# A change to a kernel

A Trainium2 kernel in raw Bass. Each change is traced through the code before it is run; then its result is given, and at the end why.

## The inputs

From the reference program:

~~~python
kernel_name = 'mk_adj_preln_d2_adj_r2_5f3689'
~~~

The reference program's inputs, by name, type and shape:

~~~text
x: float32 [4096, 128]
adj: float32 [4096, 4096]
L0_gnn_weight: float32 [128, 128]
L0_gnn_bias: float32 [128]
L1_gnn_context: float32 [4096, 256]
L1_gnn_W_common: float32 [128, 256]
L1_gnn_w_left: float32 [128]
L1_gnn_b_left: float32 []
L1_gnn_w_right: float32 [128]
L1_gnn_b_right: float32 []
~~~

## The kernel

This version passes the check below. Parts that the changes do not touch are left out, as marked.

~~~python
import math
from contextlib import ExitStack
import concourse.bass as bass
from concourse import mybir
F32 = mybir.dt.float32
F16 = mybir.dt.float16
BF16 = mybir.dt.bfloat16
I8 = mybir.dt.int8
ALU = mybir.AluOpType
ACT = mybir.ActivationFunctionType
AX_X = mybir.AxisListType.X
RMAX = bass.bass_isa.ReduceOp.max
P = 128
Q = 32
NQ = P // Q
L = 4
CH = L * P
XSLOTS = 4
HB = 2
HALVES = L // HB
TSLOTS = 4
XT_AHEAD = 4
BESIDE = 8
MIN_NORM2 = 1e-30
MAX_NORM = 1.0 - 1e-5
ARTANH_RIM = 6.103033822758835
ARTANH_CLIP = 1.0 - 1e-7
LN_EPS = 1e-5
SLOPE = 0.2
SCALE = 4096.0
class Steps:
    def __init__(self, eng, sem, base=0):
        self.eng, self.sem, self.base, self.n = eng, sem, base, 0
    def __call__(self, ins):
        self.n += 1
        ins.then_inc(self.sem, 1)
        self.eng.wait_ge(self.sem, self.base + self.n)
def bass_two_graph_layers(nc, x, adj, weight, bias, context, w_common, w_left, b_left, w_right, b_right, out):
    N, D = x.shape
    C = context.shape[1]
    NK = N // P
    NC = N // CH
    TH = NC * HALVES
    GW = 2 * D + 2
    assert D == P and NC % 2 == 0 and NC >= 4 and w_common.shape == (P, C)
    with ExitStack() as ctx:
        def sb(name, shape, dt):
            return ctx.enter_context(nc.sbuf_tensor(name, shape, dt))
        def sem(name):
            return ctx.enter_context(nc.semaphore(name))
        mask = sb("mask", [P, NC, NK, CH], I8)
        h2_room = sb("h2_room", [P, NK * D * 4], I8)
        phase_1_bytes = NK * D * 4 + XSLOTS * CH * L * 4 + TSLOTS * CH * 4
        phase_2_bytes = 2 * NK * GW * 2 + 3 * 2 * L * CH * 2
        room = sb("room", [P, max(phase_1_bytes, phase_2_bytes) + CH * 4], I8)
        relu_u = sb("relu_u", [P, L, D], F32)
        xk = sb("xk", [P, L, D], F32)
        ident = sb("ident", [P, P], F32)
        r_col = sb("r_col", [P, NK], F32)
        factors = sb("factors", [P, 4, NK], F32)
        a_col, b_col, s1_col, s0_col = (factors[:, n, :] for n in range(4))
        post = sb("post", [P, 64], F32)
        stats = sb("stats", [P, L, 6], F32)
        mv = sb("mv", [P, L, 2], F32)
        powers = sb("powers", [P, 2 * L], F32)
        euler = sb("euler", [P, 1], F32)
        constants = sb("constants", [P, 3], F32)
        def view(tensor, offset, shape, dt):
            size = {F32: 4, F16: 2, BF16: 2}[dt]
            n = 1
            for s in shape:
                n *= s
            v = tensor[:, offset:offset + n * size].bitcast(dt)
            if len(shape) == 2:
                v = v.rearrange("p (a b) -> p a b", a=shape[0])
            if len(shape) == 3:
                v = v.rearrange("p (a b c) -> p a b c", a=shape[0], b=shape[1])
            return v
        o = 0
        xt = view(room, o, [NK, D], F32)
        o += NK * D * 4
        loaded = view(room, o, [XSLOTS, L * NQ, L * Q], F32)
        o += XSLOTS * CH * L * 4
        turned = view(room, o, [TSLOTS, CH], F32)
        o = room.shape[1] - CH * 4
        support_T = view(room, o, [CH], F32)
        o = 0
        G = [None, None]
        for w in (0, 1):
            G[w] = view(room, o, [NK, GW], F16)
            o += NK * GW * 2
        pos, neg = [], []
        for slots in (pos, neg):
            for _ in range(3):
                slots.append(view(room, o, [L, CH], BF16))
                o += L * CH * 2
        nl_even = support_T
        h2 = view(h2_room, 0, [NK, D], F32)
        o = 0
        summed = view(h2_room, o, [L, GW], F32)
        o += L * GW * 4
        neg_part = view(h2_room, o, [2, GW], F32)
        o += 2 * GW * 4
        y = view(h2_room, o, [L, D], F32)
        o += L * D * 4
        x1k = view(h2_room, o, [L, D], F32)
        nl = [nl_even, relu_u[:].rearrange("p l d -> p (l d)")]
        scratch = mask[:, :, :, :].rearrange("p c k i -> p (c k i)")
        place = [NC * NK * CH]
        for n, slots in enumerate((pos, neg, pos, neg)):
            slots.append(view(scratch, n * L * CH * 2, [L, CH], BF16))
        def tmp(shape):
            n = 4
            for d in shape:
                n *= d
            place[0] -= n
            assert place[0] >= NK * CH
            return view(scratch, place[0], shape, F32)
        cx, v_rows, w_wide, lr, extreme = tmp([NK, C]), tmp([2, C]), tmp([2, P]), tmp([2, NK]), tmp([NK])
        neg_l, wlr, Wc = tmp([NK]), tmp([4]), tmp([C])
        x_in, h, mx = tmp([NK, D]), tmp([NK, D]), tmp([NK, D + 1])
        W_in, WT, b_colv, hb_colv = tmp([D]), tmp([D + 1]), tmp([1]), tmp([1])
        bias_b, hb, b_sq = tmp([D]), tmp([D]), tmp([D])
        hT, fb = tmp([2, L * P]), tmp([XT_AHEAD, D])
        stats0, mv0 = tmp([NK, 6]), tmp([NK, 2])
        sv, table_cells = tmp([26, NK]), tmp([5])
        products = x_in.rearrange("p k d -> p (k d)")[:, 0:BESIDE * C].rearrange("p (k c) -> p k c", c=C)
        ps = ctx.enter_context(nc.psum_tensor("ps", [P, 8, 512], F32))
        acc = [ps[:, 0, :], ps[:, 1, :]]
        support, sq1, sq2 = (ps[:, n, :].rearrange("p (l d) -> p l d", l=L) for n in (5, 6, 7))
        ps_hT = [ps[:, 0, :], ps[:, 1, :]]
        ps_mx = [ps[:, n:n + 2, 0:2 * (D + 1)].rearrange("p n (a d) -> p n a d", a=2) for n in (2, 6)]
        ps_v, ps_W = ps[:, 4, :], ps[:, 5, 0:P + 1]
        nl_dram = nc.dram_tensor("neg_left", (NK, P), F32, kind="Internal").ap()
        weights_in, context_weights_in = sem("weights_in"), sem("context_weights_in")
        x_in_sem, cx_in = [sem(f"x_loaded_{l}") for l in range(L)], [sem(f"context_loaded_{l}") for l in range(L)]
        zeroed, ident_made, powers_made = sem("ident_zeroed"), sem("ident_made"), sem("powers_made")
        adj_in = [sem(f"adj_loaded_{s}") for s in range(XSLOTS)]
        block_turned, block_multiplied, half_signed = sem("block_turned"), sem("block_multiplied"), sem("half_signed")
        dve_step, pool_step, weight_heads, weights_summed = (sem("dve_step"), sem("pool_step"), sem("weight_heads"),
                                                            sem("weights_summed"))
# ... lines 142 to 151 left out
        v_made, v_copied = sem("v_made"), sem("v_copied")
        beside_step, rmax_all, nl_stored, factors_ready = (sem("beside_step"), sem("rmax_all"), sem("nl_stored"),
                                                           sem("factors_ready"))
        support_copied, support_turned = sem("support_copied"), sem("support_turned")
        relu_ready, u_squared, relu_squared = sem("relu_ready"), sem("u_squared"), sem("relu_squared")
        sums_ready, norms_ready = sem("sums_ready"), sem("norms_ready")
# ... lines 158 to 171 left out
        def nodes(t):
            return t.rearrange("(s b l q) d -> s b q l d", b=NQ, l=L, q=Q)
        x_n, out_n = nodes(x), nodes(out)
        x_l, cx_l = (t.rearrange("(s b l q) d -> l b q s d", b=NQ, l=L, q=Q) for t in (x, context))
        adj_n = adj.rearrange("(s r p) (g b j) -> s g b p r j", r=CH // Q, p=Q, b=NQ, j=L * Q)
        def pick(view_, c):
            if isinstance(c, int):
                return view_[c]
            v = view_[bass.ds(c, 1)]
            names = "abdefg"[:len(v.shape) - 1]
            return v.rearrange(f"z {' '.join(names)} -> (z {names[0]}) {' '.join(names[1:])}")
        def chunked(eng, chunk):
            chunk(0, 0)
            chunk(1, 1)
            with eng.Fori(1, NC // 2) as pair:
                chunk(pair * 2, 0)
                chunk(pair * 2 + 1, 1)
        def cols(t, start, n):
            return t[:, start:start + n] if isinstance(start, int) else t[:, bass.ds(start, n)]
        def nl_count(c, parity):
            if isinstance(c, int):
                return 16 * (c // 2 + 1)
            return c * 8 + (8 if parity else 16)
        def slot(c, g):
            return g % 3 if isinstance(c, int) and c == 0 else (3, 4, 0, 1)[g % 4]
        def by_l(t, l, j=None):
            v = t.rearrange("p (s l) d -> p l s d", l=L)[:, l]
            return v if j is None else v[:, j * L:(j + 1) * L]
        def cols_l(t, l, j=None):
            v = t.rearrange("p (s l) -> p l s", l=L)[:, l]
            return v if j is None else v[:, j * L:(j + 1) * L]
        groups = [(u // 2, u % 2, [L * s + u // 2 for s in range(L * (u % 2), L * (u % 2) + L)])
                  for u in range(NK // L)]
        NG = len(groups)
        assert NK // L // 2 == L
        block = ctx.enter_context(nc.Block())
        @block.sync
        def _(sp):
            def load_nodes(t, src, into):
                for l in range(L):
                    for b in range(NQ):
                        sp.dma_start(by_l(t, l)[b * Q:(b + 1) * Q], src[l, b]).then_inc(into[l], 16)
            load_nodes(x_in, x_l, x_in_sem)
            def store_x1(p):
                sp.wait_ge(x1_ready, p + 1)
                os = pick(out_n, p)
                for b in range(NQ):
                    sp.dma_start(os[b], xk[b * Q:(b + 1) * Q]).then_inc(x1_stored, 16)
            def load_x(p):
                if not (isinstance(p, int) and p == 0):
                    sp.wait_ge(x1_stored, p * (16 * NQ))
                    sp.wait_ge(h2_ready, p)
                xs = pick(x_n, p)
                for b in range(NQ):
                    sp.dma_start(xk[b * Q:(b + 1) * Q], xs[b]).then_inc(xk_loaded, 16)
            def load(c, _):
                rows = pick(adj_n, c)
                for g in range(NC):
                    if not (isinstance(c, int) and c == 0 and g < XSLOTS):
                        sp.wait_ge(block_turned, c * NK + L * (g - XSLOTS + 1))
                    for b in range(NQ):
                        sp.dma_start(loaded[b * Q:(b + 1) * Q, g % XSLOTS], rows[g, b]).then_inc(
                            adj_in[g % XSLOTS], 16)
                    if isinstance(c, int) and c == 0 and g == XSLOTS - 1:
                        load_nodes(cx, cx_l, cx_in)
                    if g == 1 and not (isinstance(c, int) and c < 2):
                        store_x1(c - 2)
                    if g == 3 and not (isinstance(c, int) and c < 1):
                        load_x(c - 1)
            chunked(sp, load)
            store_x1(NC - 2)
            load_x(NC - 1)
            def neg_left_row(c, parity):
                sp.dma_start(nl[parity], (nl_dram[c * L:(c + 1) * L] if isinstance(c, int) else
                                          nl_dram[bass.ds(c * L, L)]).rearrange("(a l) p -> a (l p)", a=1)
                             .broadcast_to([P, CH])).then_inc(nl_loaded[parity], 16)
            def rows_out(p):
                os = pick(out_n, p)
                for b in range(NQ):
                    sp.dma_start(x1k[b * Q:(b + 1) * Q], os[b]).then_inc(x1_loaded, 16)
                sp.wait_ge(y_ready, p + 1)
                for b in range(NQ):
                    sp.dma_start(os[b], y[b * Q:(b + 1) * Q]).then_inc(out_stored, 16)
            def chunk_of_phase_2(c, parity):
                sp.wait_ge(parts_ready, c * NC - NC)
                neg_left_row(c, parity)
                rows_out(c - 2)
            sp.wait_ge(nl_stored, 16)
            sp.wait_ge(block_multiplied, NC * NK)
            sp.wait_ge(half_signed, NC * TH)
            sp.wait_ge(support_turned, NC)
            neg_left_row(0, 0)
            store_x1(NC - 1)
            neg_left_row(1, 1)
            sp.wait_ge(x1_stored, NC * 16 * NQ)
            sp.wait_ge(rest_ready, NK)
            sp.wait_ge(rest0_ready, NC)
            with sp.Fori(1, NC // 2) as pair:
                chunk_of_phase_2(pair * 2, 0)
                chunk_of_phase_2(pair * 2 + 1, 1)
            rows_out(NC - 2)
            rows_out(NC - 1)
            sp.wait_ge(out_stored, NC * 16 * NQ)
        @block.gpsimd
        def _(pool):
            nc.gpsimd.memset(euler[:], math.e)
            for n, value in enumerate((SLOPE, SCALE, 0.0)):
                nc.gpsimd.memset(constants[:, n:n + 1], value)
            nc.gpsimd.memset(powers[:, 0:L], -0.5)
            nc.gpsimd.memset(powers[:, L:2 * L], 0.5).then_inc(powers_made, 1)
            nc.gpsimd.memset(ident[:], 0.0).then_inc(zeroed, 1)
            pool.wait_ge(zeroed, 1)
            nc.gpsimd.affine_select(out=ident[:], in_=ident[:], compare_op=ALU.not_equal, fill=1.0, base=0,
                                    pattern=[[-1, P]], channel_multiplier=1).then_inc(ident_made, 1)
            pool.dma_start(Wc, w_common).then_inc(context_weights_in, 16)
            for n, w in enumerate((w_left, w_right)):
                pool.dma_start(wlr[:, n:n + 1], w.rearrange("(d a) -> d a", a=1)).then_inc(context_weights_in, 16)
            for n, w in enumerate((b_left, b_right)):
                pool.dma_start(wlr[:, 2 + n:3 + n], w.broadcast_to([P, 1])).then_inc(context_weights_in, 16)
            pool.wait_ge(powers_made, 1)
            inv_root, root = (powers[:, n:n + 1] for n in (0, L))
            def power(dst, src, exponent):
                n = src.shape[1]
                return nc.gpsimd.tensor_tensor(dst, src, exponent.broadcast_to([P, n]), ALU.pow)
            pool.wait_ge(bias_summed, 1)
            power(post[:, 1:2], post[:, 0:1], root)
            power(post[:, 3:4], post[:, 0:1], inv_root).then_inc(bias_powers, 1)
            for l in range(L):
# ... lines 300 to 316 left out
            def left_or_right(w, part):
# ... lines 318 to 326 left out
                while n:
                    dst = products[:, :, 0:n] if n > 1 else lr[:, w, ks].unsqueeze(2)
                    side(nc.gpsimd.tensor_tensor(dst, products[:, :, 0:n], products[:, :, n:2 * n], ALU.add))
                    n //= 2
            def sums_and_rows():
                side(tt(r_col[:], lr[:, 1, :], wlr[:, 3:4].broadcast_to([P, NK]), ALU.add))
                side(tt(lr[:, 0, :], lr[:, 0, :], wlr[:, 2:3].broadcast_to([P, NK]), ALU.add))
                side(tt(neg_l, constants[:, 2:3].broadcast_to([P, NK]), lr[:, 0, :], ALU.subtract))
                pool.dma_start(nl_dram.rearrange("k p -> p k"), neg_l, allow_slow_non_contiguous=True).then_inc(
                    nl_stored, 16)
            def largest():
                for k in range(1, NK):
                    so_far = r_col[:, 0:1] if k == 1 else extreme[:, k % 2:k % 2 + 1]
                    side(nc.gpsimd.tensor_scalar(extreme[:, 1 - k % 2:2 - k % 2], r_col[:, k:k + 1], so_far, None,
                                                 ALU.max))
                nc.gpsimd.partition_all_reduce(extreme[:, 2:3], extreme[:, NK % 2:NK % 2 + 1], P, RMAX).then_inc(rmax_all, 1)
                pool.wait_ge(rmax_all, 1)
            def exponents():
                R = extreme[:, 2:3].broadcast_to([P, NK])
                pool.wait_ge(nl_stored, 16)
                side(tt(a_col, lr[:, 0, :], R, ALU.add))
                side(tt(s1_col, r_col[:], R, ALU.subtract))
                side(tt(b_col, a_col, constants[:, 0:1].broadcast_to([P, NK]), ALU.mult))
                side(tt(s0_col, s1_col, constants[:, 0:1].broadcast_to([P, NK]), ALU.mult))
                nc.gpsimd.tensor_scalar(lr[:, 0, :], a_col, 0.0, None, ALU.max)
                side(nc.gpsimd.tensor_scalar(extreme, a_col, 0.0, SLOPE, ALU.min, ALU.mult))
                side(tt(lr[:, 0, :], lr[:, 0, :], extreme, ALU.add))
                side(tt(a_col, a_col, lr[:, 0, :], ALU.subtract))
                side(tt(b_col, b_col, lr[:, 0, :], ALU.subtract))
            def exponentials(n):
                two = factors[:, 2 * n:2 * n + 2, :].rearrange("p a k -> p (a k)")
                side(nc.gpsimd.tensor_tensor(two, euler[:].broadcast_to([P, 2 * NK]), two, ALU.pow))
                if n == 1:
                    nc.gpsimd.tensor_tensor(two, two, constants[:, 1:2].broadcast_to([P, 2 * NK]), ALU.mult).then_inc(
                        factors_ready, 1)
            parts = [(left_or_right, (w, part)) for w in range(2) for part in range(NK // BESIDE)]
            parts += [(sums_and_rows, ()), (largest, ()), (exponents, ()), (exponentials, (0,)),
                      (exponentials, (1,))]
            def beside(n=1):
                for _ in range(n):
                    if parts:
                        f, args = parts.pop(0)
                        f(*args)
            beside(4)
            def norms(p):
                pool.wait_ge(sums_ready, p + 1)
                nc.gpsimd.tensor_tensor(post[:, 8:16], post[:, 0:8], powers[:], ALU.pow).then_inc(norms_ready, 1)
            def inverse_std(p):
                pool.wait_ge(var_ready, p + 1)
                nc.gpsimd.tensor_tensor(post[:, 48:52], post[:, 40:44], powers[:, 0:L], ALU.pow).then_inc(std_ready, 1)
            for p in range(5):
                norms(p)
                if p < 4:
                    beside()
                inverse_std(p)
                beside()
            with pool.Fori(5, NC - 1) as p:
                norms(p)
                inverse_std(p)
            pool.wait_ge(weight_cols, 1)
            for g in range(NC):
                ks, place_of = (slice(n * L, n * L + L) for n in (g, (g - 1) % NC))
                scaled, head, rest = h2[:, place_of, :], G[0][:, ks, 0:D], G[0][:, ks, D:2 * D]
                pool.wait_ge(h2_ready, g + 1)
                if g:
                    pool.wait_ge(rest_ready, g * L)
                nc.gpsimd.tensor_tensor(scaled, h2[:, ks, :], s0_col[:, ks].unsqueeze(2).broadcast_to([P, L, D]),
                                        ALU.mult).then_inc(rest0_scaled, 1)
                pool.wait_ge(rest0_scaled, g + 1)
                nc.gpsimd.tensor_copy(head, scaled).then_inc(head0_ready, 1)
                pool.wait_ge(head0_ready, g + 1)
                nc.gpsimd.tensor_tensor(rest, scaled, head, ALU.subtract).then_inc(rest0_ready, 1)
                if g == 2:
                    norms(NC - 1)
                if g == 5:
                    inverse_std(NC - 1)
            def last_steps(c, parity):
                step = Steps(pool, pool_step, c)
                pool.wait_ge(recip_ready, c + 1)
                if not (isinstance(c, int) and c == 0):
                    pool.wait_ge(out_stored, c * (16 * NQ))
                step(nc.gpsimd.tensor_tensor(y, summed[:, :, 0:D], summed[:, :, D:2 * D], ALU.add))
                ins = nc.gpsimd.tensor_tensor(y, y, post[:, 52:52 + L].unsqueeze(2).broadcast_to([P, L, D]), ALU.mult)
                ins.then_inc(summed_read, 1)
                pool.wait_ge(y_relu, c + 1)
                pool.wait_ge(x1_loaded, c * (16 * NQ) + 16 * NQ)
                nc.gpsimd.tensor_tensor(y, y, x1k, ALU.add).then_inc(y_ready, 1)
            chunked(pool, last_steps)
        @block.tensor
        def _(pe):
            pe.wait_ge(ident_made, 1)
            pe.wait_ge(weights_in, 16 * 3)
            pe.transpose(ps_W[:, 0:P], W_in, ident[:]).then_inc(small_turned, 1)
            pe.wait_ge(bias_ready, 1)
            pe.matmul(ps_W[:, P:P + 1], W_in, hb_colv, start=True, stop=True).then_inc(small_turned, 1)
            pe.wait_ge(wt_copied, 1)
            pe.wait_ge(w_widened, 1)
            for w in range(2):
                mm = pe.matmul(ps_v[:, w * C:(w + 1) * C], w_wide[:, w, :], Wc, start=True, stop=True)
            mm.then_inc(v_made, 1)
            for u in range(NG + 1):
                if u < NG:
                    pe.wait_ge(h_ready, L * (u + 1))
                    if u >= 2:
                        pe.wait_ge(hT_copied, u - 1)
                    for n, k in enumerate(groups[u][2]):
                        mm = pe.transpose(ps_hT[u % 2][:, n * P:(n + 1) * P], h[:, k, :], ident[:])
                    mm.then_inc(hT_turned, 1)
                if u >= 1:
# ... lines 436 to 443 left out
            def turn_support(p):
                pe.wait_ge(support_copied, p + 1)
                if not (isinstance(p, int) and p == 0):
                    pe.wait_ge(relu_ready, p)
                    pe.wait_ge(u_squared, p)
                for l in range(L):
                    mm = pe.transpose(support[:, l, :], support_T[:, l * P:(l + 1) * P], ident[:])
                mm.then_inc(support_turned, 1)
            def product(c, parity):
                number = isinstance(c, int)
                if not number or c >= 2:
                    pe.wait_ge(support_copied, c - 1)
                for k in range(NK):
                    pe.wait_ge(block_turned, c * NK + k + 1)
                    if number and c == 0:
                        pe.wait_ge(xt_ready, k + 1)
                    pe.matmul(acc[parity], xt[:, k, :], turned[:, k % TSLOTS, :],
                              start=(k == 0), stop=(k == NK - 1)).then_inc(block_multiplied, 1)
                    if k == 2 and not (number and c == 0):
                        turn_support(c - 1)
            chunked(pe, product)
            turn_support(NC - 1)
            def attend(c, parity):
                number = isinstance(c, int)
                for g in range(NC):
                    pe.wait_ge(parts_ready, c * NC + g + 1)
                    for t in range(L):
                        if g == 0 and not (number and c == 0):
                            pe.wait_ge(rows_taken, c * L + t - L + 1)
                        if g == 0 and number and c == 0:
                            if t == 0:
                                pe.wait_ge(weight_cols, 1)
                            if t == 2:
                                pe.wait_ge(sums_ready, NC)
                        for kk in range(L):
                            k = g * L + kk
                            if number and c == 0 and t == 0:
                                pe.wait_ge(rest_ready, k + 1)
                                pe.wait_ge(rest0_ready, g + 1)
                            for w, part in ((0, neg), (1, pos)):
                                mm = pe.matmul(ps[:, 2 * t + w, 0:GW], part[slot(c, g)][:, kk, t * P:(t + 1) * P],
                                               G[w][:, k, :], start=(k == 0), stop=(k == NK - 1))
                        if g == NC - 1:
                            mm.then_inc(rows_summed, 1)
                        elif t == L - 1:
                            mm.then_inc(parts_used, 1)
            chunked(pe, attend)
        @block.scalar
        def _(act):
# ... lines 493 to 499 left out
            def copy_hT(u):
                act.wait_ge(hT_turned, u + 1)
                if u >= 2:
                    act.wait_ge(mx_done, u - 1)
                nc.scalar.activation(hT[:, u % 2, :], ps_hT[u % 2], ACT.Copy).then_inc(hT_copied, 1)
            def copy_mx(u):
                l, j, ks = groups[u]
                act.wait_ge(mx_done, u + 1)
                nc.scalar.activation(by_l(mx, l, j).rearrange("p (n a) d -> p n a d", a=2), ps_mx[u % 2],
                                     ACT.Copy).then_inc(mx_copied, 1)
# ... lines 510 to 531 left out
            def bias_part(k):
                if k >= XT_AHEAD:
                    act.wait_ge(xt_ready, k - XT_AHEAD + 1)
                nc.scalar.activation(fb[:, k % XT_AHEAD, :], hb, ACT.Copy, scale=sv[:, 14, k:k + 1]).then_inc(
                    fb_ready, 1)
# ... lines 537 to 539 left out
            def post_steps(p):
                row = p * L
                def copy():
                    act.wait_ge(block_multiplied, p * NK + NK)
                    if not (isinstance(p, int) and p == 0):
                        act.wait_ge(support_turned, p)
                    nc.scalar.activation(support_T[:], acc_of[0], ACT.Copy).then_inc(support_copied, 1)
                def squares():
                    act.wait_ge(relu_ready, p + 1)
                    nc.scalar.activation(sq1, support, ACT.Square).then_inc(u_squared, 1)
                    nc.scalar.activation(sq2, relu_u[:], ACT.Square).then_inc(relu_squared, 1)
                def tanh():
                    act.wait_ge(shrunk_ready, p + 1)
                    nc.scalar.activation(post[:, 28:32], post[:, 24:28], ACT.Tanh).then_inc(tanh_ready, 1)
                def normed():
                    act.wait_ge(norm2_ready, p + 1)
                    if isinstance(p, int) and p == NC - 1:
                        act.wait_ge(rest0_ready, 1)
                    for l in range(L):
                        dst = (h2[:, row + l, :] if isinstance(p, int) else
                               h2[:, bass.ds(row + l, 1), :].rearrange("p o d -> p (o d)"))
                        ins = nc.scalar.activation(dst, xk[:, l, :], ACT.Relu, bias=post[:, 36 + l:37 + l],
                                                   scale=post[:, 48 + l:49 + l])
                    ins.then_inc(h2_ready, 1)
                return {0: copy, 4: squares, 9: tanh, 15: normed}
            acc_of = [None]
            def signs(c, parity):
                number = isinstance(c, int)
                acc_of[0] = acc[1 - parity]
                steps = {} if number and c == 0 else post_steps(c - 1)
                mc = mask[:, c] if number else mask[:, bass.ds(c, 1)].rearrange("p o k i -> p (o k) i")
                for half in range(TH):
                    act.wait_ge(block_turned, c * NK + HB * (half + 1))
                    slots = half % HALVES * HB
                    nc.scalar.activation(mc[:, half * HB:(half + 1) * HB, :], turned[:, slots:slots + HB, :],
                                         ACT.Sign).then_inc(half_signed, 1)
                    if number and c == 0:
                        for k in range(XT_AHEAD + half * HB, min(NK, XT_AHEAD + (half + 1) * HB)):
                            bias_part(k)
                    if half in steps:
                        steps[half]()
            chunked(act, signs)
            acc_of[0] = acc[1]
            last = post_steps(NC - 1)
            last[0]()
            act.wait_ge(half_signed, NC * TH)
            def edges(c, parity):
                number = isinstance(c, int)
                mc = mask[:, c] if number else mask[:, bass.ds(c, 1)].rearrange("p o k i -> p (o k) i")
                for g in range(NC):
                    if number and c == 0:
                        act.wait_ge(h2_ready, g + 1)
                        for k in range(g * L, g * L + L):
                            nc.scalar.activation(G[1][:, k, 0:D], h2[:, k, :], ACT.Copy,
                                                 scale=s1_col[:, k:k + 1]).then_inc(head_ready, 1)
                    if number and c == 0:
                        if g >= 3:
                            act.wait_ge(parts_used, g - 2)
                    elif number and c == 1 and g < 2:
                        act.wait_ge(edges_ready, NC)
                    elif g == 3:
                        act.wait_ge(rows_summed, c * L)
                    else:
                        act.wait_ge(parts_used, c * (NC - 1) + g - 3 if g > 3 else
                                    c * (NC - 1) - (NC - 1) + g + 5)
                    nc.scalar.activation(neg[slot(c, g)], mc[:, g * L:(g + 1) * L, :], ACT.Relu,
                                         scale=4.0).then_inc(edges_ready, 1)
                    if number and c == 0 and g == 0:
                        last[4]()
                    if g == 0:
                        act.wait_ge(nl_loaded[parity], nl_count(c, parity))
                    for kk in range(HB, L):
                        k = g * L + kk
                        ins = nc.scalar.activation(pos[slot(c, g)][:, kk, :], nl[parity], ACT.Sign, scale=-1.0,
                                                   bias=r_col[:, k:k + 1])
                    ins.then_inc(signs_ready, 1)
                    if number and c == 0 and g in (2, 6):
                        last[9 if g == 2 else 15]()
                    if g == 2 and not (number and c == 0):
                        scale_rows(c - 1)
                    if g == NC // 2 and not (number and c == 0):
                        relu_rows(c - 1)
            def relu_rows(p):
                act.wait_ge(summed_read, p + 1)
                nc.scalar.activation(y, y, ACT.Relu).then_inc(y_relu, 1)
            def scale_rows(p):
                for t in range(L):
                    act.wait_ge(rows_summed, p * L + t + 1)
                    if not (isinstance(p, int) and p == 0 and t < 2):
                        act.wait_ge(rows_taken, p * L + t - 1)
                    nc.scalar.activation(neg_part[:, t % 2, :], ps[:, 2 * t, 0:GW], ACT.Copy,
                                         scale=cols(b_col, p * L + t, 1)).then_inc(neg_scaled, 1)
            chunked(act, edges)
            scale_rows(NC - 1)
            relu_rows(NC - 1)
        @block.vector
        def _(dve):
            v = nc.vector
            step = Steps(dve, dve_step)
            def affine0(l):
                dve.wait_ge(rstd0_ready, l + 1)
                v.scalar_tensor_tensor(out=cols_l(sv[:, 3, :], l), in0=by_l(mv0, l)[:, :, 0], scalar=-1.0,
                                       in1=cols_l(sv[:, 2, :], l), op0=ALU.mult, op1=ALU.mult).then_inc(
                    affine_ready, 1)
            for l in range(L):
                dve.wait_ge(x_in_sem[l], 16 * NQ)
                ks = range(l, NK, L)
                for k in ks:
                    ins = v.bn_stats(stats0[:, k, :], x_in[:, k, :])
                if l >= 1:
                    affine0(l - 1)
                step(ins)
                for k in ks:
                    ins = v.bn_aggr(mv0[:, k, :], stats0[:, k, :])
                step(ins)
                v.tensor_scalar(cols_l(sv[:, 0, :], l), by_l(mv0, l)[:, :, 1], LN_EPS, None, ALU.add).then_inc(
# ... lines 656 to 671 left out
            def turn_block(c, k):
                g, l = k // L, k % L
                if l == 0:
                    dve.wait_ge(adj_in[g % XSLOTS], c * (16 * NQ * NC // XSLOTS) + 16 * NQ * (g // XSLOTS + 1))
                if not (isinstance(c, int) and c == 0 and k < TSLOTS):
                    dve.wait_ge(block_multiplied, c * NK + k - TSLOTS + 1)
                    if k % HB == 0:
                        dve.wait_ge(half_signed, c * TH + (k - TSLOTS) // HB + 1)
                v.transpose(
                    turned[:, k % TSLOTS, :].rearrange("p (l b i) -> p b l i", l=L, b=NQ),
                    loaded[:, g % XSLOTS, :, l * Q:(l + 1) * Q].rearrange("p (b l) q -> p b l q", b=NQ)).then_inc(
                    block_turned, 1)
            for u in range(NG + 2):
                if u < NG:
# ... lines 686 to 694 left out
            MB = mx[:, :, D]
# ... lines 696 to 713 left out
            v.tensor_scalar(sv[:, 5:7, :], sv[:, 5:7, :], MIN_NORM2, None, ALU.max).then_inc(roots_asked, 1)
            for k in range(TSLOTS):
                turn_block(0, k)
            dve.wait_ge(roots_done, 1)
# ... lines 718 to 724 left out
            XY = sv[:, 16, :]
            step(v.tensor_tensor(XY, P1, MB, ALU.mult))
            step(v.tensor_scalar(XY, XY, 2.0, 1.0, ALU.mult, ALU.add))
            A, B, DEN = sv[:, 17, :], sv[:, 18, :], sv[:, 19, :]
# ... lines 729 to 750 left out
            def tangent(k):
                dve.wait_ge(fb_ready, k + 1)
                v.scalar_tensor_tensor(out=xt[:, k, :], in0=mx[:, k, 0:D], scalar=T1[:, k:k + 1],
                                       in1=fb[:, k % XT_AHEAD, :], op0=ALU.mult, op1=ALU.add).then_inc(xt_ready, 1)
            POST = 6
            def post_steps(p):
                first = isinstance(p, int) and p == 0
                chain = Steps(dve, dve_step, p * POST + step.n)
                UI, RN, INV, F, VN, TH_, TF, CO = (post[:, a:b] for a, b in (
                    (8, 12), (12, 16), (16, 20), (20, 24), (24, 28), (28, 32), (32, 36), (56, 60)))
                def relu():
                    dve.wait_ge(support_turned, p + 1)
                    v.tensor_scalar(relu_u[:], support, 0.0, None, ALU.max).then_inc(relu_ready, 1)
                def sums_u():
                    dve.wait_ge(u_squared, p + 1)
                    v.reduce_sum(post[:, 0:4], sq1, AX_X)
                def sums_relu():
                    dve.wait_ge(relu_squared, p + 1)
                    chain(v.reduce_sum(post[:, 4:8], sq2, AX_X))
                    v.tensor_scalar(post[:, 0:8], post[:, 0:8], MIN_NORM2, None, ALU.max).then_inc(sums_ready, 1)
                def shrink():
                    dve.wait_ge(norms_ready, p + 1)
                    chain(v.tensor_scalar(F, UI, ARTANH_RIM, 1.0, ALU.mult, ALU.min))
                    v.tensor_tensor(VN, F, RN, ALU.mult).then_inc(shrunk_ready, 1)
                def coefficient():
                    dve.wait_ge(tanh_ready, p + 1)
                    v.reciprocal(INV, VN)
                    chain(v.scalar_tensor_tensor(out=TF, in0=TH_, scalar=MAX_NORM, in1=F, op0=ALU.min, op1=ALU.mult))
                    chain(v.tensor_tensor(CO, TF, INV, ALU.mult))
                def residual(ls):
                    if ls[0] == 0:
                        dve.wait_ge(xk_loaded, p * (16 * NQ) + 16 * NQ)
                    for l in ls:
                        ins = v.scalar_tensor_tensor(out=xk[:, l, :], in0=relu_u[:, l, :], scalar=CO[:, l:l + 1],
                                                     in1=xk[:, l, :], op0=ALU.mult, op1=ALU.add)
                    if ls[-1] == L - 1:
                        ins.then_inc(x1_ready, 1)
                def spread(ls):
                    if ls[0] == 0:
                        dve.wait_ge(x1_ready, p + 1)
                    for l in ls:
                        ins = v.bn_stats(stats[:, l, :], xk[:, l, :])
                    if ls[-1] == L - 1:
                        chain(ins)
                def variance():
                    v.memset(post[:, 61:62], 0.0)
                    for l in range(L):
                        ins = v.bn_aggr(mv[:, l, :], stats[:, l, :])
                    chain(ins)
                    v.tensor_scalar(post[:, 40:44], mv[:, :, 1], LN_EPS, None, ALU.add).then_inc(var_ready, 1)
                def affine():
                    dve.wait_ge(std_ready, p + 1)
                    if not first:
                        dve.wait_ge(h2_ready, p)
                    v.scalar_tensor_tensor(out=post[:, 36:40], in0=mv[:, :, 0], scalar=-1.0, in1=post[:, 48:52],
                                           op0=ALU.mult, op1=ALU.mult).then_inc(norm2_ready, 1)
                    chain_len[0] = chain.n
                return {7: relu, 12: sums_u, 13: sums_relu, 17: shrink, 19: coefficient,
                        21: lambda: residual((0, 1)), 22: lambda: residual((2, 3)), 23: lambda: spread((0, 1)),
                        24: lambda: spread((2, 3)), 25: variance, 29: affine}
            chain_len = [0]
            def turn(c, parity):
                number = isinstance(c, int)
                steps = {} if number and c == 0 else post_steps(c - 1)
                for k in range(NK):
                    if not (number and c == 0 and k < TSLOTS):
                        turn_block(c, k)
                    if number and c == 0:
                        tangent(k)
                    if k in steps:
                        steps[k]()
            chunked(dve, turn)
            last = [f for _, f in sorted(post_steps(NC - 1).items())]
            dve.wait_ge(block_multiplied, NC * NK)
            dve.wait_ge(factors_ready, 1)
            for w, s_col in ((0, s0_col), (1, s1_col)):
                ins = v.tensor_copy(G[w][:, :, 2 * D], s_col[:])
            ins.then_inc(weight_heads, 1)
            dve.wait_ge(weight_heads, 1)
            for w, s_col in ((0, s0_col), (1, s1_col)):
                ins = v.tensor_tensor(G[w][:, :, 2 * D + 1], s_col[:], G[w][:, :, 2 * D], ALU.subtract)
            ins.then_inc(weight_cols, 1)
            last.pop(0)()
            def compare(c, parity, g):
                dve.wait_ge(edges_ready, c * NC + g + 1)
                for kk in range(HB):
                    k = g * L + kk
                    ins = v.tensor_scalar(pos[slot(c, g)][:, kk, :], nl[parity], r_col[:, k:k + 1], -1.0,
                                          ALU.is_le, ALU.add)
                ins.then_inc(compared, 1)
            def split(c, parity):
                number = isinstance(c, int)
                dve.wait_ge(nl_loaded[parity], nl_count(c, parity))
                ahead = not (number and c == 0)
                if ahead:
                    compare(c, parity, 0)
                for g in range(NC):
                    pos_g, neg_g = pos[slot(c, g)], neg[slot(c, g)]
                    if not ahead:
                        compare(c, parity, g)
                        for k in range(g * L, g * L + L):
                            dve.wait_ge(head_ready, k + 1)
                            v.scalar_tensor_tensor(out=G[1][:, k, D:2 * D], in0=h2[:, k, :],
                                                   scalar=s1_col[:, k:k + 1], in1=G[1][:, k, 0:D],
                                                   op0=ALU.mult, op1=ALU.subtract).then_inc(rest_ready, 1)
                    dve.wait_ge(signs_ready, c * NC + g + 1)
                    dve.wait_ge(compared, c * NC + g + 1)
                    v.tensor_tensor(pos_g, pos_g, neg_g, ALU.add).then_inc(coded, 1)
                    if ahead and g + 1 < NC:
                        compare(c, parity, g + 1)
                    dve.wait_ge(coded, c * NC + g + 1)
                    v.tensor_scalar(neg_g, pos_g, 3.0, None, ALU.is_equal)
                    v.tensor_scalar(pos_g, pos_g, 4.0, None, ALU.is_ge).then_inc(parts_ready, 1)
                    if not ahead:
                        for _ in range({0: 2, 1: 1, 2: 3, 3: 3, 5: 1}.get(g, 0)):
                            last.pop(0)()
                    if g == 1 and ahead:
                        take_rows(c - 1)
            def take_rows(p):
                if not (isinstance(p, int) and p == 0):
                    dve.wait_ge(summed_read, p)
                for t in range(L):
                    dve.wait_ge(neg_scaled, p * L + t + 1)
                    v.scalar_tensor_tensor(out=summed[:, t, :], in0=ps[:, 2 * t + 1, 0:GW],
                                           scalar=cols(a_col, p * L + t, 1), in1=neg_part[:, t % 2, :],
                                           op0=ALU.mult, op1=ALU.add).then_inc(rows_taken, 1)
                dve.wait_ge(rows_taken, p * L + L)
                v.tensor_tensor(post[:, 56:60], summed[:, :, 2 * D], summed[:, :, 2 * D + 1], ALU.add).then_inc(
                    weights_summed, 1)
                dve.wait_ge(weights_summed, p + 1)
                v.reciprocal(post[:, 52:56], post[:, 56:60]).then_inc(recip_ready, 1)
            chunked(dve, split)
            take_rows(NC - 1)
_INS = ['x', 'adj', 'L0_gnn_weight', 'L0_gnn_bias', 'L1_gnn_context', 'L1_gnn_W_common', 'L1_gnn_w_left',
        'L1_gnn_b_left', 'L1_gnn_w_right', 'L1_gnn_b_right']
_OUTS = [((4096, 128), 'float32')]
def kernel(**inputs):
    import numpy as _np
    import concourse.bacc as _bacc
    from concourse import mybir as _mybir
    from concourse.bass_utils import run_bass_kernel_spmd as _run
    nc = _bacc.Bacc("TRN2", target_bir_lowering=False, num_devices=1)
    arrays, args = {}, []
    for name in _INS:
        a = _np.ascontiguousarray(inputs[name])
        if a.ndim == 0 or name.endswith(("b_left", "b_right")):
            a = a.reshape(1, 1)
        arrays[f"in_{name}_dram"] = a
        args.append(nc.dram_tensor(f"in_{name}_dram", a.shape, _mybir.dt.from_np(a.dtype), kind="ExternalInput").ap())
    for i, (shape, dtype) in enumerate(_OUTS):
        dt = _mybir.dt.from_np(_np.dtype(dtype))
        args.append(nc.dram_tensor(f"out_{i}_dram", shape, dt, kind="ExternalOutput").ap())
    bass_two_graph_layers(nc, *args)
    r = _run(nc, [arrays], core_ids=[0])
    return r.results[0]["out_0_dram"]
~~~

## The check

Each version is built for the chip and then run in the instruction-level simulator with its race detector on. The run must end, and the outputs must be finite and agree with the reference within bounds. A version can fail by a data race, a semaphore race, a deadlock, NaN or inf, wrong values, a read of memory that it has not written, or a refusal by the build. The simulator fills memory that was never written with NaN and refuses most reads of bytes that still belong to an earlier tile.

## Change 1, to the kernel above

~~~diff
--- before.py
+++ after.py
@@ -50,7 +50,8 @@
             return ctx.enter_context(nc.semaphore(name))
         mask = sb("mask", [P, NC, NK, CH], I8)
         h2_room = sb("h2_room", [P, NK * D * 4], I8)
-        phase_1_bytes = NK * D * 4 + XSLOTS * CH * L * 4 + TSLOTS * CH * 4
+        XT_BYTES = NK * D * 4
+        phase_1_bytes = XT_BYTES + XSLOTS * CH * L * 4 + TSLOTS * CH * 4
         phase_2_bytes = 2 * NK * GW * 2 + 3 * 2 * L * CH * 2
         room = sb("room", [P, max(phase_1_bytes, phase_2_bytes) + CH * 4], I8)
         relu_u = sb("relu_u", [P, L, D], F32)
@@ -84,17 +85,17 @@
         turned = view(room, o, [TSLOTS, CH], F32)
         o = room.shape[1] - CH * 4
         support_T = view(room, o, [CH], F32)
-        o = 0
+        half_slot = L * CH * 2
+        nl_at = XT_BYTES
+        assert nl_at == 4 * half_slot and (NC - XSLOTS) % XSLOTS == 0
+        nl_even = view(room, nl_at, [CH], F32)
+        o = nl_at + CH * 4
         G = [None, None]
         for w in (0, 1):
             G[w] = view(room, o, [NK, GW], F16)
             o += NK * GW * 2
-        pos, neg = [], []
-        for slots in (pos, neg):
-            for _ in range(3):
-                slots.append(view(room, o, [L, CH], BF16))
-                o += L * CH * 2
-        nl_even = support_T
+        places = [n * half_slot for n in range(4)] + [o, o + half_slot]
+        pos, neg = ([view(room, at, [L, CH], BF16) for at in places[n::2]] for n in (0, 1))
         h2 = view(h2_room, 0, [NK, D], F32)
         o = 0
         summed = view(h2_room, o, [L, GW], F32)
@@ -238,13 +239,16 @@
                         store_x1(c - 2)
                     if g == 3 and not (isinstance(c, int) and c < 1):
                         load_x(c - 1)
-            chunked(sp, load)
-            store_x1(NC - 2)
-            load_x(NC - 1)
             def neg_left_row(c, parity):
                 sp.dma_start(nl[parity], (nl_dram[c * L:(c + 1) * L] if isinstance(c, int) else
                                           nl_dram[bass.ds(c * L, L)]).rearrange("(a l) p -> a (l p)", a=1)
                              .broadcast_to([P, CH])).then_inc(nl_loaded[parity], 16)
+            chunked(sp, load)
+            sp.wait_ge(nl_stored, 16)
+            sp.wait_ge(block_turned, NC * NK - (XSLOTS - 1) * L)
+            neg_left_row(0, 0)
+            store_x1(NC - 2)
+            load_x(NC - 1)
             def rows_out(p):
                 os = pick(out_n, p)
                 for b in range(NQ):
@@ -256,11 +260,6 @@
                 sp.wait_ge(parts_ready, c * NC - NC)
                 neg_left_row(c, parity)
                 rows_out(c - 2)
-            sp.wait_ge(nl_stored, 16)
-            sp.wait_ge(block_multiplied, NC * NK)
-            sp.wait_ge(half_signed, NC * TH)
-            sp.wait_ge(support_turned, NC)
-            neg_left_row(0, 0)
             store_x1(NC - 1)
             neg_left_row(1, 1)
             sp.wait_ge(x1_stored, NC * 16 * NQ)
@@ -396,7 +395,7 @@
                 nc.gpsimd.tensor_copy(head, scaled).then_inc(head0_ready, 1)
                 pool.wait_ge(head0_ready, g + 1)
                 nc.gpsimd.tensor_tensor(rest, scaled, head, ALU.subtract).then_inc(rest0_ready, 1)
-                if g == 2:
+                if g == 1:
                     norms(NC - 1)
                 if g == 5:
                     inverse_std(NC - 1)
@@ -606,6 +605,8 @@
                                          scale=4.0).then_inc(edges_ready, 1)
                     if number and c == 0 and g == 0:
                         last[4]()
+                    if g == (1 if number else 2) and not (number and c == 0):
+                        scale_rows(c - 1)
                     if g == 0:
                         act.wait_ge(nl_loaded[parity], nl_count(c, parity))
                     for kk in range(HB, L):
@@ -615,8 +616,6 @@
                     ins.then_inc(signs_ready, 1)
                     if number and c == 0 and g in (2, 6):
                         last[9 if g == 2 else 15]()
-                    if g == 2 and not (number and c == 0):
-                        scale_rows(c - 1)
                     if g == NC // 2 and not (number and c == 0):
                         relu_rows(c - 1)
             def relu_rows(p):
@@ -822,6 +821,7 @@
             chunked(dve, turn)
             last = [f for _, f in sorted(post_steps(NC - 1).items())]
             dve.wait_ge(block_multiplied, NC * NK)
+            dve.wait_ge(half_signed, NC * TH)
             dve.wait_ge(factors_ready, 1)
             for w, s_col in ((0, s0_col), (1, s1_col)):
                 ins = v.tensor_copy(G[w][:, :, 2 * D], s_col[:])
@@ -856,7 +856,8 @@
                     dve.wait_ge(signs_ready, c * NC + g + 1)
                     dve.wait_ge(compared, c * NC + g + 1)
                     v.tensor_tensor(pos_g, pos_g, neg_g, ALU.add).then_inc(coded, 1)
-                    if ahead and g + 1 < NC:
+                    rows_at = 0 if number and c == 1 else 1
+                    if ahead and g + 1 < NC and g != rows_at:
                         compare(c, parity, g + 1)
                     dve.wait_ge(coded, c * NC + g + 1)
                     v.tensor_scalar(neg_g, pos_g, 3.0, None, ALU.is_equal)
@@ -864,8 +865,9 @@
                     if not ahead:
                         for _ in range({0: 2, 1: 1, 2: 3, 3: 3, 5: 1}.get(g, 0)):
                             last.pop(0)()
-                    if g == 1 and ahead:
+                    if g == rows_at and ahead:
                         take_rows(c - 1)
+                        compare(c, parity, g + 1)
             def take_rows(p):
                 if not (isinstance(p, int) and p == 0):
                     dve.wait_ge(summed_read, p)
~~~

### Trace

1. Hunks in order, with N=4096: NK=32, NC=8, TH=16, GW=258, CH=512, L=4.
 - `XT_BYTES` names NK*D*4 = 16384.
 - Room layout: `nl_even` moves off `support_T`; G[0], G[1] and the six `pos`/`neg` places move; two asserts are added.
 - SP: `neg_left_row` is defined earlier. `neg_left_row(0, 0)` is issued after waits on `nl_stored` and `block_turned`, before `store_x1(NC - 2)`.
 - SP: the later waits on `block_multiplied`, `half_signed` and `support_turned` go.
 - Pool: `norms(NC - 1)` moves from g=2 to g=1.
 - ACT: `scale_rows(c - 1)` now follows the neg Relu, at g=1 for c=1 and g=2 for the looped chunks, ahead of the signs.
 - DVE: wait `half_signed, NC * TH` added before the G columns.
 - DVE: `take_rows` comes at g=0 for c=1 and g=1 otherwise, with the next compare behind it.

2. Bytes of `room`. Phase 1: xt 0..16384, loaded 16384..49152 (8192 per slot), turned 49152..57344 (2048 per slot). Size is 57600+2048 = 59648, with support_T at 57600..59648. New phase 2: places 0, 4096, 8192, 12288; nl_even 16384..18432; G[0] 18432..34944; G[1] 34944..51456; then 51456 and 55552. The end is 59648, exactly the size. The asserts hold: 4*4096 = 16384 and (8-4)%4 = 0. `places[n::2]` gives pos 0, 8192, 51456 and neg 4096, 12288, 55552. Both are lists, so the later `append` works.

3. Does the nl_even DMA land on live adjacency? It covers part of loaded slot 0. That slot is last filled for c=7, g=4 and last read by k=16..19, where `block_turned` reaches 224+20 = 244. The wait is `NC * NK - (XSLOTS - 1) * L` = 256-12 = 244. The earlier adj DMAs into the slot are ordered through DVE's `adj_in` wait. Its DRAM source is covered by `sp.wait_ge(nl_stored, 16)`. First count is 16 = nl_count(0, 0).

4. Can SP stall there in a cycle? Turning k up to 19 of chunk 7 needs adj DMAs already issued, and post steps 7, 12, 13, 17 for p=6. The residual is at k=21 and needs `load_x(6)`, issued inside chunk 7 at g=3. `store_x1(6)` and `load_x(7)` are needed only later. `nl_stored` comes from the ninth Pool part, run at p=2, so no cycle.

5. Refills of nl_even: c=2 waits `parts_ready` 8, after DVE waited for `signs_ready` 8 and issued its compares with `compared` waited. Both readers of chunk 0 are finished. Count 2*8+16 = 32 is two DMAs on parity 0.

6. Who still needs the three removed SP waits? They stood before the DMA into support_T, no longer its target. `neg_left_row(1, 1)` writes relu_u. It follows `store_x1(7)`, hence `x1_ready` 8; DVE reached that after `relu_squared` 8 and its own residual. `rows_out` writes h2_room after `rest_ready` 32 and `rest0_ready` 8, which stay.

7. neg[2] at 55552..59648 covers support_T, a new alias, and most of turned slot 3. ACT first writes it at c=0, g=2. Could PE still be transposing support_T? `last[4]()` runs at g=0 and waits `relu_ready` 8. DVE's relu waited `support_turned` 8, so PE's reads are complete. Turned slot 3: `last[0]()` waited `block_multiplied` 256, and ACT's own reads are covered by `act.wait_ge(half_signed, NC * TH)`. ACT's earlier support_T write is ordered through the same chain.

8. neg[0], neg[1], pos[0], pos[1] lie on xt. PE is its only reader, and both ACT and DVE waited `block_multiplied` 256 before writing. pos[2] (51456..55552) lies on turned slots 1, 2, 3; DVE's compare needs ACT's signs finished, which the added `dve.wait_ge(half_signed, NC * TH)` (128) gives.

9. G[1] reaches 51456, over turned slots 0 and 1. DVE's column writes follow `block_multiplied` and the new `half_signed` wait. ACT's heads follow its own same two waits. G[0] covers loaded slots; Pool waits `weight_cols`, behind both. The loaded reads are finished, since each matmul waited `block_turned`. The nl_even row ends at 18432 where G[0] starts, so the early DMA and these writers are disjoint.

10. Does DVE waiting 128 hang? ACT's last sign needs `block_turned` 256 and the post steps of p=6, all issued by DVE in `turn` before the wait. No.

11. Pool `norms(7)` at g=1: needs `sums_ready` 8. Pool g=1 needs `rest_ready` 4, given in DVE g=0, which then pops sums_u and sums_relu. These need ACT's squares at g=0. DVE g=1 pops shrink and waits `norms_ready` 8, and Pool has issued `rest0_ready` 2 for PE beforehand. Variance at DVE g=3 precedes Pool's g=5; affine at DVE g=5 precedes ACT's normed at g=6. No cycle.

12. c=1. ACT g=0: neg[3], `nl_loaded[1]`, signs, `signs_ready` 9. DVE g=0: compare, add, no compare(1), `parts_ready` 9, `take_rows(0)`. ACT g=1: neg[4], `edges_ready` 10, `scale_rows(0)` on `rows_summed` 1..4. For t=2, 3 it waits `rows_taken` 1, 2, which DVE is already supplying. PE finishes chunk 0 from `parts_ready` 8. DVE then does compare(1) on `edges_ready` 10, ACT the signs of g=1. Both proceed.

13. c=2. ACT g=2 waits `parts_used` 14-7+7 = 14, PE's g=6 of chunk 1, which needs only older parts. Then `edges_ready` 19 and `scale_rows(1)`. DVE g=1 has `signs_ready` 18, posts `parts_ready` 18, takes rows, then compare(2) finds 19. `summed_read` 1 comes from Pool after `recip_ready` 1, with no need of chunk 2. The last chunk repeats this; the tail calls are unchanged. Every g+1 is compared once: at rows_at by the moved call, elsewhere by the old one.

14. Does the earlier `take_rows(0)` hit h2? `summed` and `neg_part` lie on h2 rows 0..12. `scale_rows(0)` waits `rows_summed` 1, behind PE's `rest_ready` 32 and `rest0_ready` 8 waits, so h2 is dead. For neg_part reuse at p=1, t=0, the wait is `rows_taken` 3, the reader of p=0, t=2. PSUM: PE rewrites banks 2t, 2t+1 only after `rows_taken` t+1, and DVE read after `neg_scaled`, so no engine pair meets in a bank. The Trainium skill, in its PSUM page, calls for exactly such guarding by bank.

15. `post[:, 56:60]` is written by `take_rows(0)` after the p=7 residual read it; DVE waited `x1_ready` 8 in spread. Slots 3 and 4 lie over mask chunk 0, whose reads end with ACT's wait `edges_ready` 8; DVE's compare follows edges 9 and 10.

16. Weighing: no fault found. The riskiest accesses are neg[2] over support_T, closed by ACT's `relu_ready` 8 wait in `last[4]()`, and the early nl_even DMA, closed by `block_turned` 244. Left-out lines touch other buffers as far as the printed names show. The forecast is a pass.

Verdict before the run: it passes the check (chance of passing: 90 in 100).

### Result

The version passed the check.

## Why change 1 passed

A near version failed with a data race:

~~~text
RaceCondition: Single-core race (core 0)
WRITE(room) without proper synchronization with prior op READ(room) which is Activation instruction #275, but this WRITE is only synchronized with Activation instructions through #274.
Prior Instruction I-3477 : ACT Activation out=[dt.int8@mask_set:R[Activation_tmp_3475][[131072, 128], [1, 1024]]] in=[dt.float32@room_set+12288:[[14912, 128], [1, 1024]], 0, 1, 0] func=ActivationFunctionType.Sign  update:S[half_signed]++1
Current Instruction I-4955 : DVE TensorCopy out=[dt.float16@room_set+17728:[[29824, 128], [258, 32]]] in=[dt.float32@factors_set+64:[[128, 128], [1, 32]]]  update:S[weight_heads]++1
~~~

From that version to this one:

~~~diff
--- before.py
+++ after.py
@@ -240,11 +240,14 @@
                     if g == 3 and not (isinstance(c, int) and c < 1):
                         load_x(c - 1)
-            chunked(sp, load)
-            store_x1(NC - 2)
-            load_x(NC - 1)
             def neg_left_row(c, parity):
                 sp.dma_start(nl[parity], (nl_dram[c * L:(c + 1) * L] if isinstance(c, int) else
                                           nl_dram[bass.ds(c * L, L)]).rearrange("(a l) p -> a (l p)", a=1)
                              .broadcast_to([P, CH])).then_inc(nl_loaded[parity], 16)
+            chunked(sp, load)
+            sp.wait_ge(nl_stored, 16)
+            sp.wait_ge(block_turned, NC * NK - (XSLOTS - 1) * L)
+            neg_left_row(0, 0)
+            store_x1(NC - 2)
+            load_x(NC - 1)
             def rows_out(p):
                 os = pick(out_n, p)
@@ -258,7 +261,4 @@
                 neg_left_row(c, parity)
                 rows_out(c - 2)
-            sp.wait_ge(nl_stored, 16)
-            sp.wait_ge(block_turned, NC * NK - (XSLOTS - 1) * L)
-            neg_left_row(0, 0)
             store_x1(NC - 1)
             neg_left_row(1, 1)
@@ -822,4 +822,5 @@
             last = [f for _, f in sorted(post_steps(NC - 1).items())]
             dve.wait_ge(block_multiplied, NC * NK)
+            dve.wait_ge(half_signed, NC * TH)
             dve.wait_ge(factors_ready, 1)
             for w, s_col in ((0, s0_col), (1, s1_col)):
~~~

The easiest break is the overlap made by moving G. G[1] now spans bytes 34944..51456 of `room`, over `turned` slot 0 (49152..51200) and the first 256 bytes of slot 1. In the earlier layout G[0] and G[1] spanned 0..33024, so DVE's column writes lay only over `xt` and `loaded`, which no printed ACT instruction reads. That distance was the protection.

DVE's last `half_signed` wait in `turn_block`, at k=30 of chunk 7, asks only for 112+13+1 = 126. Half 14 of chunk 7, the 127th Sign, reads slots 0 and 1 and is not covered. `dve.wait_ge(block_multiplied, NC * NK)` shows that PE has finished, not ACT. The added `dve.wait_ge(half_signed, NC * TH)`, 128, closes it.

The near version lacks that line. Its message matches: ACT Sign reads float32 `room_set+12288`, byte 49152, for 1024 elements; DVE TensorCopy writes float16 `room_set+17728`, byte 35456 = 34944+512, G[1]'s column `2 * D`. DVE was ordered only through Activation #274, and the Sign is #275.

The deciding rule comes from the code and the message: a write over bytes that another engine reads must be ordered after those reads, here by a wait on that reader's own increment, in step 7 through a chain of waits. The earlier `neg_left_row(0, 0)` is safe separately, at `block_turned` 244.

On a chip. No chip run of this version is shown, and a pass in the simulator leaves that open.

The trace in hindsight. The forecast was right. Step 9 decided it, with step 8 for `pos[2]` and step 10 for progress: G[1] over `turned` slots 0 and 1, closed by the new `half_signed` wait. Step 16 ranks two other accesses as riskiest, though the near version broke at step 9's.

Step 1 is false in "two asserts are added": the diff adds one assert with two conditions.

Recounted and correct: room 59648, waits 244 and 256, `nl_stored` in the ninth part at p=2, `parts_used` 14, `edges_ready` 19, h2 rows 0..12. The pass supports the no-cycle findings of steps 4, 10, 11, 12 and 13 and the early DMA of step 3 in the simulator. Step 16 leans on printed names for the left-out lines.

To carry over. When a buffer is moved onto bytes with several earlier readers, list each reading engine and check that the new writer is ordered after each one's last read, by its own wait or through a chain of waits; a wait on PE's matmuls does not cover ACT's reads of the same slots.
